# A change to a kernel

A Trainium2 kernel in Tile for eight cores. Each change is traced through the code before it is run; then its result is given, and at the end why.

## The inputs

From the reference program:

~~~python
kernel_name = 'mk_seq_preln_d1_jaxref_r8_515cb0'
~~~

The reference program's inputs, by name, type and shape, before any split over the cores:

~~~text
L0_attn_x: bfloat16 [8, 512, 256]
L0_attn_Wq: bfloat16 [256, 256]
L0_attn_bq: bfloat16 [256]
L0_attn_Wk: bfloat16 [64, 256]
L0_attn_bk: bfloat16 [64]
L0_attn_Wv: bfloat16 [64, 256]
L0_attn_bv: bfloat16 [64]
L0_attn_Wo: bfloat16 [256, 256]
L0_attn_bo: bfloat16 [256]
L0_ffn_gate_w: bfloat16 [64, 256]
L0_ffn_gu_w: bfloat16 [64, 128, 256]
L0_ffn_dp_w: bfloat16 [64, 256, 64]
L0_ffn_sh_gate_w: bfloat16 [64, 256]
L0_ffn_sh_up_w: bfloat16 [64, 256]
L0_ffn_sh_down_w: bfloat16 [256, 64]
L0_ffn_sh_gate1_w: bfloat16 [1, 256]
~~~

## The kernel

This version passes the check below. Lines that stand in the diff are not repeated here, as marked.

~~~python
# ... lines 1 to 3 stand in the diff
import concourse.bass as bass
from concourse.libnrt import (
    PhysicalAddress,
    get_dma_mask_from_physical,
    logical_to_physical_core_id,
)
BF = mybir.dt.bfloat16
F32 = mybir.dt.float32
ACT = mybir.ActivationFunctionType
ALU = mybir.AluOpType
AX = mybir.AxisListType
ALL = ("core_a", "core_b", "hbm")
GROUPS = [list(range(8))]
T = 512
NEG = -1e30
def input_shard_spec():
    return {
        "L0_attn_x": (ALL, None, None),
        "L0_ffn_gu_w": (ALL, None, None),
        "L0_ffn_dp_w": (ALL, None, None),
# ... lines 24 to 366 stand in the diff
                root = logical_to_physical_core_id(base, arm.node_id_4, trn_type="TRN2")
# ... lines 368 to 378 stand in the diff
                    tot = 0
# ... lines 380 to 396 stand in the diff
~~~

## The check

Each version is built for the chip and then run in the instruction-level simulator with its race detector on. The run must end, and the outputs must be finite and agree with the reference within bounds. A version can fail by a data race, a semaphore race, a deadlock, NaN or inf, wrong values, a read of memory that it has not written, or a refusal by the build. The simulator fills memory that was never written with NaN and refuses most reads of bytes that still belong to an earlier tile. Tile gives a tile its slot at its first write; tiles of one tag take their slots in the order in which the code first writes them, while other ready work may be reordered; a deadlock over slots is found when the kernel is built.

## Change 1, to the kernel above

~~~diff
--- before.py
+++ after.py
@@ -1,3 +1,4 @@
+import contextlib
 import numpy as np
 import ml_dtypes
 from concourse import mybir
@@ -24,343 +25,441 @@
     }
 def _consts():
     ident = np.eye(128, dtype=np.float32)
+    r = np.arange(128)
+    perm = ((r[:, None] // 32 == r[None, :] // 32) & (r[:, None] % 16 == r[None, :] % 16)).astype(np.float32)
+    src = np.concatenate([np.arange(16), np.arange(8, 16), np.arange(0, 8)])
+    selq = np.zeros((128, 4, 2, 32), np.float32)
+    selk = np.zeros((128, 4, 32), np.float32)
+    for a in range(32):
+        for j in range(4):
+            selk[16 * j + src[a], j, a] = 1.0
+            for g in range(4):
+                if j < 2:
+                    selq[64 * j + 16 * g + src[a], g, j, a] = 1.0
+    mask_t = np.where(r[None, :] > r[:, None], NEG, 0.0)
+    mats = np.concatenate([ident, perm, selq.reshape(128, 256), selk.reshape(128, 128), mask_t, mask_t.T], 1)
     d = np.arange(8, dtype=np.float32)
     theta = (10000.0 ** (-2.0 * d / 16.0)).astype(np.float32)
     ang = np.arange(1, T + 1, dtype=np.float32)[None, :] * theta[:, None]
     cos = np.cos(ang)
     sin = np.sin(ang)
-    blk = np.concatenate([cos, cos, -sin, sin], 0)
-    cs = np.tile(blk, (4, 1))
-    r = np.arange(128)
-    perm = ((r[:, None] // 32 == r[None, :] // 32) & (r[:, None] % 16 == r[None, :] % 16)).astype(np.float32)
-    mask = np.where(r[None, :] > r[:, None], NEG, 0.0).astype(np.float32)
-    return np.concatenate([ident, perm, mask, cs], 1).astype(ml_dtypes.bfloat16)
+    cs = np.tile(np.concatenate([cos, cos, -sin, sin], 0), (4, 1))
+    b = ml_dtypes.bfloat16
+    return mats.astype(b), cs.astype(b)
 def kernel(tc, ins, outs):
     nc = tc.nc
-    x_d = ins["L0_attn_x"]
     out = outs[0]
-    cst = nc.inline_tensor(_consts(), name="kconsts")
-    import contextlib
+    mats_np, cs_np = _consts()
+    mats_d = nc.inline_tensor(mats_np, name="kmats")
+    cs_d = nc.inline_tensor(cs_np, name="kcs")
     with contextlib.ExitStack() as es:
         pool = es.enter_context(tc.tile_pool(name="sb", bufs=1))
         work = es.enter_context(tc.tile_pool(name="wk", bufs=3))
-        psum = es.enter_context(tc.tile_pool(name="ps", bufs=2, space=bass.MemoryType.PSUM))
+        psum = es.enter_context(tc.tile_pool(name="ps", bufs=1, space=bass.MemoryType.PSUM))
         dram = es.enter_context(tc.tile_pool(name="dr", bufs=1, space=bass.MemoryType.DRAM))
-        def mm_ps(shape, dt=F32):
-            return psum.tile(shape, dt, tag="mm", name="mm", bufs=2)
+        def ps_tile(tag, shape, dt=F32):
+            return psum.tile(shape, dt, tag=tag, name=tag, bufs={"gu": 4, "S": 2, "av": 1, "acc": 1}[tag])
         x = pool.tile([128, 4, 256], BF, name="x")
-        nc.sync.dma_start(out=x[:], in_=x_d.rearrange("o (c p) h -> p (o c) h", p=128))
-        C = pool.tile([128, 384 + T], BF, name="C")
-        nc.scalar.dma_start(out=C[:], in_=cst[:, :])
-        ident, perm, maskq, cs = C[:, 0:128], C[:, 128:256], C[:, 256:384], C[:, 384 : 384 + T]
-        wq_n = pool.tile([128, 4, 256], BF, name="wq_n")
-        wk_n = pool.tile([128, 256], BF, name="wk_n")
-        bqk = pool.tile([128, 5], BF, name="bqk")
-        wq_s = ins["L0_attn_Wq"].rearrange("(j g a) h -> j a g h", j=4, g=4)
-        wk_s = ins["L0_attn_Wk"].rearrange("(j a) h -> j a h", j=4)
-        bq_s = ins["L0_attn_bq"].rearrange("(j g a) -> j a g", j=4, g=4)
-        bk_s = ins["L0_attn_bk"].rearrange("(j a) -> j a", j=4)
-        for j in range(4):
-            for d0, s0, n in ((0, 0, 16), (16, 8, 8), (24, 0, 8)):
-                e = nc.sync if j % 2 == 0 else nc.scalar
-                b = 32 * j + d0
-                e.dma_start(out=wq_n[b : b + n], in_=wq_s[j, s0 : s0 + n])
-                e.dma_start(out=wk_n[b : b + n], in_=wk_s[j, s0 : s0 + n])
-                e.dma_start(out=bqk[b : b + n, 0:4], in_=bq_s[j, s0 : s0 + n])
-                e.dma_start(out=bqk[b : b + n, 4:5], in_=bk_s[j, s0 : s0 + n].unsqueeze(1))
+        xs = ins["L0_attn_x"].rearrange("o (c p) h -> p (o c) h", p=128)
+        mats = pool.tile([128, 896], BF, name="mats")
+        wq_n = pool.tile([128, 2, 256], BF, name="wq_n")
+        wkv_n = pool.tile([64, 2, 256], BF, name="wkv_n")
+        b_n = pool.tile([128, 3], BF, name="b_n")
+        cs = pool.tile([128, T], BF, name="cs")
         gu_n = pool.tile([128, 8, 256], BF, name="gu_n")
-        nc.sync.dma_start(out=gu_n[:], in_=ins["L0_ffn_gu_w"].rearrange("e i h -> i e h"))
         dp_n = pool.tile([128, 2, 8, 64], BF, name="dp_n")
+        wo_n = pool.tile([128, 2, 256], BF, name="wo_n")
+        gt_n = pool.tile([65, 256], BF, name="gt_n")
+        sh_n = pool.tile([128, 256], BF, name="sh_n")
+        sd_n = pool.tile([128, 2, 64], BF, name="sd_n")
+        bvb = pool.tile([128, 64], BF, name="bvb")
+        bob = pool.tile([128, 256], BF, name="bob")
+        gus = ins["L0_ffn_gu_w"].rearrange("e i h -> i e h")
+        nc.sync.dma_start(out=x[:], in_=xs)
+        nc.scalar.dma_start(out=mats[:], in_=mats_d[:, :])
+        nc.sync.dma_start(out=gu_n[:, 0:4], in_=gus[:, 0:4])
+        nc.scalar.dma_start(out=wq_n[:], in_=ins["L0_attn_Wq"].rearrange("(c p) h -> p c h", p=128))
+        nc.sync.dma_start(out=gu_n[:, 4:8], in_=gus[:, 4:8])
+        nc.scalar.dma_start(out=wkv_n[:, 0], in_=ins["L0_attn_Wk"][:, :])
+        nc.scalar.dma_start(out=wkv_n[:, 1], in_=ins["L0_attn_Wv"][:, :])
         for ht in range(2):
-            nc.scalar.dma_start(
+            nc.sync.dma_start(
                 out=dp_n[:, ht], in_=ins["L0_ffn_dp_w"][:, 128 * ht : 128 * ht + 128].rearrange("e p i -> p e i")
             )
-        wv_n = pool.tile([64, 256], BF, name="wv_n")
-        nc.sync.dma_start(out=wv_n[:], in_=ins["L0_attn_Wv"][:, :])
-        wo_n = pool.tile([128, 2, 256], BF, name="wo_n")
+        nc.scalar.dma_start(out=cs[:], in_=cs_d[:, :])
+        nc.gpsimd.dma_start(out=b_n[:, 0:2], in_=ins["L0_attn_bq"].rearrange("(c p) -> p c", p=128))
+        nc.gpsimd.dma_start(out=b_n[0:64, 2:3], in_=ins["L0_attn_bk"][:].unsqueeze(1))
+        nc.gpsimd.dma_start(out=bvb[:], in_=ins["L0_attn_bv"][:].partition_broadcast(128))
         nc.sync.dma_start(out=wo_n[:], in_=ins["L0_attn_Wo"].rearrange("(c p) h -> p c h", p=128))
-        gt_n = pool.tile([65, 256], BF, name="gt_n")
-        nc.scalar.dma_start(out=gt_n[0:64], in_=ins["L0_ffn_gate_w"][:, :])
-        nc.scalar.dma_start(out=gt_n[64:65], in_=ins["L0_ffn_sh_gate1_w"][:, :])
-        sh_n = pool.tile([128, 256], BF, name="sh_n")
+        nc.sync.dma_start(out=bob[:], in_=ins["L0_attn_bo"][:].partition_broadcast(128))
+        nc.sync.dma_start(out=gt_n[0:64], in_=ins["L0_ffn_gate_w"][:, :])
+        nc.sync.dma_start(out=gt_n[64:65], in_=ins["L0_ffn_sh_gate1_w"][:, :])
         nc.sync.dma_start(out=sh_n[0:64], in_=ins["L0_ffn_sh_gate_w"][:, :])
         nc.sync.dma_start(out=sh_n[64:128], in_=ins["L0_ffn_sh_up_w"][:, :])
-        sd_n = pool.tile([128, 2, 64], BF, name="sd_n")
-        nc.scalar.dma_start(out=sd_n[:], in_=ins["L0_ffn_sh_down_w"].rearrange("(two p) i -> p two i", two=2))
-        bvb = pool.tile([128, 64], BF, name="bvb")
-        nc.scalar.dma_start(out=bvb[:], in_=ins["L0_attn_bv"][:].partition_broadcast(128))
-        bob = pool.tile([128, 256], BF, name="bob")
-        nc.scalar.dma_start(out=bob[:], in_=ins["L0_attn_bo"][:].partition_broadcast(128))
+        nc.sync.dma_start(out=sd_n[:], in_=ins["L0_ffn_sh_down_w"].rearrange("(two p) i -> p two i", two=2))
         land = pool.tile([128, 8, 4, 256], BF, name="land")
-        nc.gpsimd.memset(land[:].rearrange("p a b c -> p (a b c)").bitcast(F32), 0.0)
+        nc.vector.memset(land[:].rearrange("p a b c -> p (a b c)").bitcast(F32), 0.0)
         mhalf = pool.tile([128, 1], F32, name="mhalf")
-        nc.vector.memset(mhalf[:], -0.5)
-        def layernorm(src, dst, eng_src_is_f32=False):
+        nc.gpsimd.memset(mhalf[:], -0.5)
+        va = pool.tile([128, 4, 4, 17], BF, name="va")
+        nc.gpsimd.memset(va[:, :, :, 16:17], 1.0)
+        ident = mats[:, 0:128]
+        perm = mats[:, 128:256]
+        selq = mats[:, 256:512]
+        selk = mats[0:64, 512:640]
+        late_q = mats[:, 640:768]
+        late_k = mats[:, 768:896]
+        ones = pool.tile([128, 128], BF, name="ones")
+        nc.gpsimd.memset(ones[:], 1.0)
+        mps = [pool.tile([128, 516], BF, name=f"mp{i}") for i in range(2)]
+        for t in mps:
+            nc.gpsimd.memset(t[:], 0.0)
+        def transpose(dst_ps, src, k):
+            nc.tensor.transpose(dst_ps, src, ident[0:k, 0:k])
+        wg_m = [pool.tile([128, 1024], BF, name=f"wg_m{i}") for i in range(2)]
+        wd_m = pool.tile([128, 1024], BF, name="wd_m")
+        wg = [pool.tile([128, 8, 1024], BF, name=f"wg{i}") for i in range(2)]
+        wd = pool.tile([128, 8, 1024], BF, name="wd")
+        cc = es.enter_context(
+            tc.collective(replica_groups=GROUPS, shared_outs=[wg[0][:], wg[1][:], wd[:], land[:]], sems=7)
+        )
+        def bcast(k, dst, src):
+            inc = cc.remote_dma_broadcast_einops(dst[:], src[:], remote_sem=cc.sems[k], repeat="R p f -> S p R f")
+            cc.wait_inc(cc.sems[k], inc, acquire=[dst[:]])
+        def prep_gu(half):
+            ps = ps_tile("gu", [128, 2, 2, 2, 2, 64], BF)
+            for prl in range(2):
+                for kt in range(2):
+                    for e2 in range(2):
+                        transpose(ps[:, prl, kt, :, e2, :], gu_n[:, 4 * half + 2 * prl + e2, kt * 128 : kt * 128 + 128], 128)
+            pf = ps[:].rearrange("p a b c d e -> p (a b c d e)")
+            nc.scalar.copy(wg_m[half][:, 0:512], pf[:, 0:512])
+            nc.vector.tensor_copy(wg_m[half][:, 512:1024], pf[:, 512:1024])
+            bcast(half, wg[half], wg_m[half])
+        def prep_dp():
+            ps = ps_tile("gu", [128, 4, 2, 128], BF)
+            for pr in range(4):
+                for tw in range(2):
+                    transpose(ps[:, pr, tw], dp_n[:, tw, 2 * pr : 2 * pr + 2].rearrange("p a b -> p (a b)"), 128)
+            pf = ps[:].rearrange("p a b c -> p (a b c)")
+            nc.scalar.copy(wd_m[:, 0:512], pf[:, 0:512])
+            nc.vector.tensor_copy(wd_m[:, 512:1024], pf[:, 512:1024])
+            bcast(2, wd, wd_m)
+        def layernorm(src, dst):
             st = work.tile([128, 6], F32, name="st")
             nc.vector.bn_stats(st[:], src)
             mv = work.tile([128, 2], F32, name="mv")
             nc.vector.bn_aggr(mv[:], st[:])
-            rs = work.tile([128, 1], F32, name="rs")
             ve = work.tile([128, 1], F32, name="ve")
             nc.vector.tensor_scalar(ve[:], mv[:, 1:2], 1e-5, None, ALU.add)
+            rs = work.tile([128, 1], F32, name="rs")
             nc.gpsimd.tensor_tensor(rs[:], ve[:], mhalf[:], ALU.pow)
             nc.vector.tensor_scalar(dst, src, mv[:, 0:1], rs[:], ALU.subtract, ALU.mult)
-        def transpose(dst_ps, src, k):
-            nc.tensor.transpose(dst_ps, src, ident[0:k, 0:k])
-        wmine = pool.tile([128, 3072], BF, name="wmine")
-        guT = wmine[:, 0:2048].rearrange("p (pr kt ty m) -> p pr kt ty m", pr=4, kt=2, ty=2)
-        for pr in range(4):
-            ps = mm_ps([128, 2, 2, 2, 64], BF)
-            for kt in range(2):
-                for e2 in range(2):
-                    transpose(
-                        ps[:, kt, e2].rearrange("p a b -> p (a b)"),
-                        gu_n[:, 2 * pr + e2, kt * 128 : (kt + 1) * 128],
-                        128,
-                    )
-            for kt in range(2):
-                dst = guT[:, pr, kt].rearrange("p ty (e2 m) -> p ty e2 m", e2=2)
-                nc.any.tensor_copy(dst, ps[:, kt].rearrange("p e2 ty m -> p ty e2 m"))
-        dpT = wmine[:, 2048:3072].rearrange("p (pr two h) -> p pr two h", pr=4, two=2)
-        for pr in range(4):
-            ps = mm_ps([128, 2, 128], BF)
-            for tw in range(2):
-                transpose(ps[:, tw], dp_n[:, tw, 2 * pr : 2 * pr + 2].rearrange("p a b -> p (a b)"), 128)
-            nc.any.tensor_copy(dpT[:, pr], ps[:])
-        wall = pool.tile([128, 8, 3072], BF, name="wall")
-        cc = es.enter_context(tc.collective(replica_groups=GROUPS, shared_outs=[wall[:], land[:]], sems=3))
-        inc = cc.remote_dma_broadcast_einops(wall[:], wmine[:], remote_sem=cc.sems[0], repeat="R p f -> S p R f")
-        cc.wait_inc(cc.sems[0], inc, acquire=[wall[:]])
-        wqT = pool.tile([128, 2, 5, 128], BF, name="wqT")
-        for kt in range(2):
-            ps = mm_ps([128, 5, 128], BF)
-            for g in range(4):
-                transpose(ps[:, g], wq_n[:, g, kt * 128 : (kt + 1) * 128], 128)
-            transpose(ps[:, 4], wk_n[:, kt * 128 : (kt + 1) * 128], 128)
-            nc.any.tensor_copy(wqT[:, kt], ps[:])
-        wvT = pool.tile([128, 2, 64], BF, name="wvT")
-        ps = mm_ps([128, 2, 64], BF)
-        for kt in range(2):
-            transpose(ps[:, kt], wv_n[:, kt * 128 : (kt + 1) * 128], 64)
-        nc.any.tensor_copy(wvT[:], ps[:])
-        woT = pool.tile([128, 2, 256], BF, name="woT")
-        ps = mm_ps([128, 2, 256], BF)
-        for kt in range(2):
-            for ot in range(2):
-                transpose(ps[:, kt, ot * 128 : (ot + 1) * 128], wo_n[:, ot, kt * 128 : (kt + 1) * 128], 128)
-        nc.any.tensor_copy(woT[:], ps[:])
-        gtT = pool.tile([128, 2, 66], BF, name="gtT")
-        shT = pool.tile([128, 2, 128], BF, name="shT")
-        sdT = pool.tile([64, 2, 128], BF, name="sdT")
-        ps = mm_ps([128, 2, 66], BF)
-        for kt in range(2):
-            transpose(ps[:, kt, 0:65], gt_n[:, kt * 128 : (kt + 1) * 128], 65)
-        nc.any.tensor_copy(gtT[:, :, 0:65], ps[:, :, 0:65])
-        ps = mm_ps([128, 2, 128], BF)
-        for kt in range(2):
-            transpose(ps[:, kt], sh_n[:, kt * 128 : (kt + 1) * 128], 128)
-        nc.any.tensor_copy(shT[:], ps[:])
-        ps = mm_ps([64, 2, 128], BF)
-        for tw in range(2):
-            transpose(ps[:, tw], sd_n[:, tw], 128)
-        nc.any.tensor_copy(sdT[:], ps[:])
         xb = pool.tile([128, 4, 256], F32, name="xb")
         xhT = pool.tile([128, 2, T], BF, name="xhT")
-        for i in range(4):
+        def ln1(i):
             xh = work.tile([128, 256], BF, name="xh")
             layernorm(x[:, i], xh[:])
-            ps = mm_ps([128, 2, 128], BF)
+            ps = ps_tile("S", [128, 2, 128], BF)
             for kt in range(2):
                 transpose(ps[:, kt], xh[:, kt * 128 : (kt + 1) * 128], 128)
-            nc.any.tensor_copy(xhT[:, :, i * 128 : (i + 1) * 128], ps[:])
-            nc.gpsimd.tensor_tensor(xb[:, i], x[:, i], bob[:], ALU.add)
+            nc.scalar.copy(xhT[:, :, i * 128 : (i + 1) * 128], ps[:])
+        wqT = pool.tile([128, 2, 4, 128], BF, name="wqT")
+        wkvT = pool.tile([128, 2, 192], BF, name="wkvT")
+        bqk = pool.tile([128, 5], F32, name="bqk")
+        def prep_qkv():
+            for kt in range(2):
+                ps = ps_tile("S", [128, 4, 2, 64])
+                for ot in range(2):
+                    nc.tensor.matmul(
+                        ps[:, :, ot], wq_n[:, ot, kt * 128 : kt * 128 + 128], selq, start=True, stop=True,
+                        skip_group_check=True,
+                    )
+                wf = wqT[:, kt].rearrange("p a b -> p (a b)")
+                pf = ps[:].rearrange("p a b c -> p (a b c)")
+                if kt == 0:
+                    nc.scalar.copy(wf, pf)
+                else:
+                    nc.vector.tensor_copy(wf, pf)
+            ps = ps_tile("av", [128, 2, 192])
+            for kt in range(2):
+                sl = slice(kt * 128, kt * 128 + 128)
+                nc.tensor.matmul(ps[:, kt, 0:128], wkv_n[:, 0, sl], selk, start=True, stop=True, skip_group_check=True)
+                nc.tensor.matmul(
+                    ps[:, kt, 128:192], wkv_n[:, 1, sl], ident[0:64, 0:64], start=True, stop=True, skip_group_check=True
+                )
+            nc.scalar.copy(wkvT[:], ps[:])
+            ps = ps_tile("acc", [128, 5])
+            for g in range(4):
+                for ot in range(2):
+                    nc.tensor.matmul(
+                        ps[64 * ot : 64 * ot + 64, g : g + 1], selq[:, 64 * g : 64 * g + 64], b_n[:, ot : ot + 1],
+                        start=True, stop=True, skip_group_check=True,
+                    )
+            nc.tensor.matmul(ps[:, 4:5], selk, b_n[0:64, 2:3], start=True, stop=True, skip_group_check=True)
+            nc.vector.tensor_copy(bqk[:], ps[:])
         qT = pool.tile([128, 4, T], BF, name="qT")
         kT = pool.tile([128, T], BF, name="kT")
-        for g in [4, 0, 1, 2, 3]:
-            ps = mm_ps([128, T])
+        def qkv(t0, t1):
+            n = t1 - t0
+            sl = slice(t0, t1)
+            ps = ps_tile("S", [128, n])
             for kt in range(2):
-                nc.tensor.matmul(ps[:], wqT[:, kt, g], xhT[:, kt], start=kt == 0, stop=kt == 1)
-            if g < 4:
-                nc.vector.scalar_tensor_tensor(qT[:, g], ps[:], bqk[:, g : g + 1], cs, ALU.add, ALU.mult)
-            else:
-                k32 = work.tile([128, T], BF, name="k32")
-                nc.vector.scalar_tensor_tensor(k32[:], ps[:], bqk[:, 4:5], cs, ALU.add, ALU.mult)
-                ps2 = mm_ps([128, T])
-                nc.tensor.matmul(ps2[:], perm, k32[:], start=True, stop=True)
-                nc.scalar.copy(kT[:], ps2[:])
-        va = pool.tile([128, 4, 4, 17], BF, name="va")
-        nc.vector.memset(va[:, :, :, 16:17], 1.0)
-        for i in range(4):
-            ps = mm_ps([128, 64])
+                nc.tensor.matmul(ps[:], wkvT[:, kt, 0:128], xhT[:, kt, sl], start=kt == 0, stop=kt == 1)
+            k32 = work.tile([128, 384], BF, name="k32")
+            nc.vector.scalar_tensor_tensor(k32[:, 0:n], ps[:], bqk[:, 4:5], cs[:, sl], ALU.add, ALU.mult)
+            for g in range(4):
+                pq = ps_tile("gu", [128, n])
+                for kt in range(2):
+                    nc.tensor.matmul(pq[:], wqT[:, kt, g], xhT[:, kt, sl], start=kt == 0, stop=kt == 1)
+                nc.vector.scalar_tensor_tensor(qT[:, g, sl], pq[:], bqk[:, g : g + 1], cs[:, sl], ALU.add, ALU.mult)
+            ps2 = ps_tile("S", [128, n])
+            nc.tensor.matmul(ps2[:], perm, k32[:, 0:n], start=True, stop=True)
+            nc.scalar.copy(kT[:, sl], ps2[:])
+            for i in range(t0 // 128, t1 // 128):
+                pv = ps_tile("S", [128, 64])
+                for kt in range(2):
+                    nc.tensor.matmul(
+                        pv[:], xhT[:, kt, i * 128 : (i + 1) * 128], wkvT[:, kt, 128:192], start=kt == 0, stop=kt == 1
+                    )
+                nc.vector.tensor_tensor(
+                    va[:, i, :, 0:16],
+                    pv[:].rearrange("p (j d) -> p j d", j=4),
+                    bvb[:].rearrange("p (j d) -> p j d", j=4),
+                    ALU.add,
+                )
+        wsm = pool.tile([128, 2, 450], BF, name="wsm")
+        sdT = pool.tile([64, 256], BF, name="sdT")
+        def prep_small():
+            ps = ps_tile("acc", [128, 2, 450], BF)
             for kt in range(2):
-                nc.tensor.matmul(ps[:], xhT[:, kt, i * 128 : (i + 1) * 128], wvT[:, kt], start=kt == 0, stop=kt == 1)
-            nc.vector.tensor_tensor(
-                va[:, i, :, 0:16],
-                ps[:].rearrange("p (j d) -> p j d", j=4),
-                bvb[:].rearrange("p (j d) -> p j d", j=4),
-                ALU.add,
+                sl = slice(kt * 128, (kt + 1) * 128)
+                for ot in range(2):
+                    transpose(ps[:, kt, ot * 128 : (ot + 1) * 128], wo_n[:, ot, sl], 128)
+                transpose(ps[:, kt, 256:384], sh_n[:, sl], 128)
+                transpose(ps[:, kt, 384:449], gt_n[:, sl], 65)
+            nc.scalar.copy(wsm[:, :, 0:449], ps[:, :, 0:449])
+            ps = ps_tile("S", [64, 2, 128], BF)
+            for tw in range(2):
+                transpose(ps[:, tw], sd_n[:, tw], 128)
+            nc.vector.tensor_copy(sdT[:], ps[:].rearrange("p a b -> p (a b)"))
+        woT = wsm[:, :, 0:256]
+        shT = wsm[:, :, 256:384]
+        gtT = wsm[:, :, 384:449]
+        avs = {}
+        def attention(i):
+            q_sl = slice(i * 128, (i + 1) * 128)
+            L = (i + 1) * 128
+            nh = (4, 2, 1, 1)[i]
+            mx = work.tile([128, 16], F32, name="mx", bufs=2)
+            for h0 in range(0, 16, nh):
+                S = ps_tile("S", [128, nh, L])
+                for h in range(nh):
+                    g, j = divmod(h0 + h, 4)
+                    rows = slice(32 * j, 32 * j + 32)
+                    nc.tensor.matmul(
+                        S[:, h], qT[rows, g, q_sl], kT[rows, 0:L], start=h == 0, stop=False, skip_group_check=True
+                    )
+                for J in range(4):
+                    rows = slice(32 * J, 32 * J + 32)
+                    nc.tensor.matmul(
+                        S[:, :, i * 128 + 32 * J : i * 128 + 32 * J + 32], late_k[rows],
+                        ident[rows, rows].unsqueeze(1).to_broadcast([32, nh, 32]),
+                        start=False, stop=J == 3, skip_group_check=True,
+                    )
+                nc.vector.tensor_reduce(mx[:, h0 : h0 + nh], S[:], AX.X, ALU.max)
+                yield
+            mp = mps[i % 2]
+            nc.vector.tensor_scalar(
+                mp[:].rearrange("p (g r) -> p g r", r=129)[:, :, 0:128:32],
+                mx[:].rearrange("p (g j) -> p g j", g=4), -1.0, None, ALU.mult,
             )
-        def attention_tile(i, av):
-            n = (i + 1) * 128
+            pm = ps_tile("S", [128, 4, 128], BF)
             for g in range(4):
-                for jp in range(2):
-                    S = psum.tile([128, 2, 512], F32, tag="big", name="S", bufs=2)
-                    for jl in range(2):
-                        j = 2 * jp + jl
-                        nc.tensor.matmul(
-                            S[:, jl, 0:n],
-                            qT[32 * j : 32 * j + 32, g, i * 128 : (i + 1) * 128],
-                            kT[32 * j : 32 * j + 32, 0:n],
-                            start=True,
-                            stop=True,
-                        )
-                    dg = S[:, :, i * 128 : n]
-                    nc.vector.tensor_tensor(dg, dg, maskq.unsqueeze(1).to_broadcast([128, 2, 128]), ALU.add)
-                    nm = work.tile([128, 2], F32, name="nm")
-                    nc.vector.tensor_reduce(nm[:], S[:, :, 0:n], AX.X, ALU.max)
-                    nb = work.tile([128, 2], F32, name="nb")
-                    nc.vector.tensor_scalar(nb[:], nm[:], -0.25, None, ALU.mult)
-                    P = work.tile([128, 2, 512], BF, name="P")
-                    for jl in range(2):
-                        nc.scalar.activation(P[:, jl, 0:n], S[:, jl, 0:n], ACT.Exp, bias=nb[:, jl : jl + 1], scale=0.25)
-                    for jl in range(2):
-                        j = 2 * jp + jl
-                        h = 4 * j + g
-                        pt = mm_ps([128, 4, 128], BF)
-                        for kt in range(i + 1):
-                            transpose(pt[:, kt], P[:, jl, kt * 128 : (kt + 1) * 128], 128)
-                        PT = work.tile([128, 4, 128], BF, name="PT")
-                        nc.vector.tensor_copy(PT[:, 0 : i + 1], pt[:, 0 : i + 1])
-                        for kt in range(i + 1):
+                transpose(pm[:, g], mp[:, g * 128 : (g + 1) * 128], 128)
+            mR = work.tile([128, 4, 128], BF, name="mR", bufs=2)
+            nc.scalar.copy(mR[:], pm[:])
+            yield
+            av = ps_tile("av", [128, 16, 17])
+            avs[i] = av
+            PT = work.tile([128, 4, 4, 4, 128], BF, name="PT", bufs=2)
+            def weigh(kt, j):
+                for g in range(4):
+                    nc.tensor.matmul(
+                        av[:, 4 * j + g], PT[:, kt, j, g], va[:, kt, j],
+                        start=(kt == i and j == 0 and g == 0), stop=(kt == 0), skip_group_check=True,
+                    )
+            prev = None
+            for kt in range(i, -1, -1):
+                for j in range(4):
+                    S = ps_tile("S", [128, 4, 128])
+                    rows = slice(32 * j, 32 * j + 32)
+                    nc.tensor.matmul(
+                        S[:], kT[rows, kt * 128 : (kt + 1) * 128], qT[rows, :, q_sl],
+                        start=True, stop=False, skip_group_check=True,
+                    )
+                    nc.tensor.matmul(
+                        S[:], ones[rows], mR[rows], start=False, stop=kt != i, skip_group_check=True,
+                    )
+                    if kt == i:
+                        for J in range(4):
+                            rows = slice(32 * J, 32 * J + 32)
                             nc.tensor.matmul(
-                                av[:, h],
-                                PT[:, kt],
-                                va[:, kt, j],
-                                start=(g == 0 and j == 0 and kt == 0),
-                                stop=(kt == i),
-                                skip_group_check=True,
+                                S[:, :, rows], late_q[rows], ident[rows, rows].unsqueeze(1).to_broadcast([32, 4, 32]),
+                                start=False, stop=J == 3, skip_group_check=True,
                             )
+                    nc.scalar.activation(PT[:, kt, j], S[:], ACT.Exp, scale=0.25)
+                    if prev:
+                        weigh(*prev)
+                    prev = (kt, j)
+                    yield
+            weigh(*prev)
         x1 = pool.tile([128, 4, 256], F32, name="x1")
         x2T = pool.tile([128, 2, T], BF, name="x2T")
-        wTd = dram.tile([66, T], BF, name="wTd")
-        wT = pool.tile([66, T], BF, name="wT")
-        def post_tile(i, av):
+        wTd = dram.tile([4, 66, 128], BF, name="wTd")
+        wb = {}
+        def post(i, wscale):
+            av = avs[i]
             rl = work.tile([128, 16], F32, name="rl")
             nc.vector.reciprocal(rl[:], av[:, :, 16])
             y = work.tile([128, 16, 16], BF, name="y")
             nc.vector.tensor_tensor(y[:], av[:, :, 0:16], rl[:].unsqueeze(2).to_broadcast([128, 16, 16]), ALU.mult)
-            pt = mm_ps([128, 2, 128], BF)
+            pt = ps_tile("S", [128, 2, 128], BF)
             yf = y[:].rearrange("p a b -> p (a b)")
             for c in range(2):
                 transpose(pt[:, c], yf[:, c * 128 : (c + 1) * 128], 128)
             yT = work.tile([128, 2, 128], BF, name="yT")
-            nc.any.tensor_copy(yT[:], pt[:])
-            po = mm_ps([128, 256])
+            nc.scalar.copy(yT[:], pt[:])
+            yield
+            po = ps_tile("S", [128, 256])
             for c in range(2):
                 nc.tensor.matmul(po[:], yT[:, c], woT[:, c], start=c == 0, stop=c == 1)
             nc.vector.tensor_tensor(x1[:, i], po[:], xb[:, i], ALU.add)
             xh = work.tile([128, 256], BF, name="xh")
             layernorm(x1[:, i], xh[:])
-            pt = mm_ps([128, 2, 128], BF)
+            yield
+            pt = ps_tile("S", [128, 2, 128], BF)
             for c in range(2):
                 transpose(pt[:, c], xh[:, c * 128 : (c + 1) * 128], 128)
-            nc.any.tensor_copy(x2T[:, :, i * 128 : (i + 1) * 128], pt[:])
-            pl = mm_ps([128, 66])
+            nc.scalar.copy(x2T[:, :, i * 128 : (i + 1) * 128], pt[:])
+            yield
+            pl = ps_tile("S", [128, 65])
             for c in range(2):
-                nc.tensor.matmul(
-                    pl[:, 0:65], x2T[:, c, i * 128 : (i + 1) * 128], gtT[:, c, 0:65], start=c == 0, stop=c == 1
-                )
+                nc.tensor.matmul(pl[:], x2T[:, c, i * 128 : (i + 1) * 128], gtT[:, c], start=c == 0, stop=c == 1)
             lg = work.tile([128, 65], F32, name="lg")
-            nc.vector.tensor_copy(lg[:], pl[:, 0:65])
+            nc.vector.tensor_copy(lg[:], pl[:])
+            yield
             m8 = work.tile([128, 8], F32, name="m8")
             nc.vector.max(m8[:], lg[:, 0:64])
             nb = work.tile([128, 1], F32, name="nb1")
             nc.vector.tensor_scalar(nb[:], m8[:, 0:1], -1.0, None, ALU.mult)
             ex = work.tile([128, 64], F32, name="ex")
             nc.scalar.activation(ex[:], lg[:, 0:64], ACT.Exp, bias=nb[:], scale=1.0)
+            sg = work.tile([128, 1], F32, name="sg")
+            nc.scalar.activation(sg[:], lg[:, 64:65], ACT.Exp, scale=-1.0)
             mr = work.tile([128, 64], F32, name="mr")
             nc.vector.match_replace(mr[:], m8[:], lg[:, 0:64], 3e38)
             sel = work.tile([128, 64], F32, name="sel")
-            sm = work.tile([128, 1], F32, name="sm")
-            nc.vector.scalar_tensor_tensor(sel[:], mr[:], 3e38, ex[:], ALU.is_ge, ALU.mult, accum_out=sm[:])
-            rsm = work.tile([128, 1], F32, name="rsm")
+            sm = work.tile([128, 2], F32, name="sm")
+            nc.vector.scalar_tensor_tensor(sel[:], mr[:], 3e38, ex[:], ALU.is_ge, ALU.mult, accum_out=sm[:, 0:1])
+            nc.vector.tensor_scalar(sm[:, 1:2], sg[:], 1.0, None, ALU.add)
+            rsm = work.tile([128, 2], F32, name="rsm")
             nc.vector.reciprocal(rsm[:], sm[:])
-            w = work.tile([128, 66], BF, name="w")
-            nc.vector.tensor_scalar(w[:, 0:64], sel[:], rsm[:], None, ALU.mult)
-            sg = work.tile([128, 1], F32, name="sg")
-            nc.scalar.activation(sg[:], lg[:, 64:65], ACT.Exp, scale=-1.0)
-            nc.vector.tensor_scalar(sg[:], sg[:], 1.0, None, ALU.add)
-            with nc.allow_low_precision(reason="gate in bf16"):
-                nc.vector.reciprocal(w[:, 64:65], sg[:])
-            pw = mm_ps([66, 128], BF)
-            nc.tensor.transpose(pw[0:65], w[:, 0:65], ident)
-            nc.vector.tensor_copy(wT[0:65, i * 128 : (i + 1) * 128], pw[0:65])
-        NT = 256
-        wb = pool.tile([128, 32, T], BF, name="wb")
-        wbs = pool.tile([64, T], BF, name="wbs")
-        def spread_w(hf):
-            sl = slice(hf * NT, (hf + 1) * NT)
-            nc.sync.dma_start(out=wTd[0:65, sl], in_=wT[0:65, sl])
-            src = wTd[0:64, sl].rearrange("(pr two) t -> two pr t", two=2)
+            w = work.tile([128, 65], BF, name="w")
+            nc.vector.tensor_scalar(
+                w[:, 0:64].rearrange("p (e2 pr) -> p pr e2", e2=2),
+                sel[:].rearrange("p (pr e2) -> p pr e2", e2=2),
+                rsm[:, 0:1], wscale, ALU.mult, ALU.mult,
+            )
+            nc.vector.tensor_scalar(w[:, 64:65], rsm[:, 1:2], wscale, None, ALU.mult)
+            yield
+            pw = ps_tile("S", [65, 128], BF)
+            nc.tensor.transpose(pw[:], w[:], ident)
+            wT = work.tile([65, 128], BF, name="wT")
+            nc.scalar.copy(wT[:], pw[:])
+            nc.sync.dma_start(out=wTd[i, 0:65], in_=wT[:])
+            wbi = work.tile([128, 32, 128], BF, name="wb", bufs=2)
+            wbs = work.tile([64, 128], BF, name="wbs", bufs=2)
+            wb[i] = (wbi, wbs)
             for e2 in range(2):
-                e = nc.sync if e2 == 0 else nc.scalar
-                e.dma_start(out=wb[64 * e2 : 64 * e2 + 64, :, sl], in_=src[e2].partition_broadcast(64))
-            nc.sync.dma_start(out=wbs[:, sl], in_=wTd[64, sl].partition_broadcast(64))
+                nc.sync.dma_start(
+                    out=wbi[64 * e2 : 64 * e2 + 64].rearrange("p a b -> p (a b)"),
+                    in_=wTd[i, 32 * e2 : 32 * e2 + 32].rearrange("a b -> (a b)").partition_broadcast(64),
+                )
+            nc.sync.dma_start(out=wbs[:], in_=wTd[i, 64].partition_broadcast(64))
         res = pool.tile([128, 4, 256], BF, name="res")
-        def experts(hf):
-            sl = slice(hf * NT, (hf + 1) * NT)
-            acc = psum.tile([128, 2, 256], F32, tag="acc", name="acc", bufs=1)
-            for pg in range(17):
-                gu = psum.tile([128, 2, 2, NT], F32, tag="big", name="gu", bufs=2)
-                if pg < 16:
-                    for ty in range(2):
-                        for pp in range(2):
-                            pr = 2 * pg + pp
-                            lw = wall[:, pr // 4, 0:2048].rearrange("p (pr kt ty m) -> p pr kt ty m", pr=4, kt=2, ty=2)
-                            for kt in range(2):
-                                nc.tensor.matmul(
-                                    gu[:, ty, pp], lw[:, pr % 4, kt, ty], x2T[:, kt, sl], start=kt == 0, stop=kt == 1
-                                )
-                    P, n = 128, 2
-                    wt = wb[:, 2 * pg : 2 * pg + 2, sl]
+        def experts(i, tanh):
+            sl = slice(i * 128, (i + 1) * 128)
+            wbi, wbs = wb[i]
+            acc = ps_tile("acc", [128, 256])
+            groups = [(8, 0)] + [(rp, h) for h in range(2) for rp in range(4)]
+            pend = []
+            def down(gi, t3):
+                rp, h = groups[gi]
+                P, n = (64, 1) if rp == 8 else (128, 4)
+                for q in range(n):
+                    if rp == 8:
+                        rw = sdT[:]
+                    else:
+                        r, pr = 2 * rp + q // 2, 2 * h + q % 2
+                        rw = wd[:, r, 256 * pr : 256 * pr + 256]
+                    nc.tensor.matmul(
+                        acc[:], t3[0:P, q], rw, start=(gi == 0 and q == 0), stop=(gi == 8 and q == n - 1),
+                        skip_group_check=True,
+                    )
+            for gi, (rp, h) in enumerate(groups):
+                shared = rp == 8
+                P, n = (64, 1) if shared else (128, 4)
+                bank = []
+                for ty in range(2):
+                    ps = ps_tile("gu", [128, 4, 128])
+                    bank.append(ps)
+                    for q in range(n):
+                        for kt in range(2):
+                            if shared:
+                                lw = shT[:, kt, ty * 64 : ty * 64 + 64]
+                            else:
+                                r, prl = 2 * rp + q // 2, q % 2
+                                o = ((prl * 2 + kt) * 2 + ty) * 128
+                                lw = wg[h][:, r, o : o + 128]
+                            nc.tensor.matmul(
+                                ps[0:P, q], lw, x2T[:, kt, sl], start=kt == 0, stop=kt == 1, skip_group_check=True
+                            )
+                gp, up = bank[0][0:P, 0:n], bank[1][0:P, 0:n]
+                if shared:
+                    wt = wbs[:].unsqueeze(1)
+                    view = lambda t: t[0:P, 0:n]
                 else:
-                    for ty in range(2):
-                        for kt in range(2):
-                            nc.tensor.matmul(
-                                gu[0:64, ty, 0],
-                                shT[:, kt, ty * 64 : ty * 64 + 64],
-                                x2T[:, kt, sl],
-                                start=kt == 0,
-                                stop=kt == 1,
-                            )
-                    P, n = 64, 1
-                    wt = wbs[:, sl].unsqueeze(1)
-                s = work.tile([128, 2, NT], BF, name="s")
-                nc.scalar.activation(s[0:P, 0:n], gu[0:P, 0, 0:n], ACT.Silu)
-                t2 = work.tile([128, 2, NT], BF, name="t2")
-                nc.vector.tensor_tensor(t2[0:P, 0:n], s[0:P, 0:n], gu[0:P, 1, 0:n], ALU.mult)
-                t3 = work.tile([128, 2, NT], BF, name="t3")
-                nc.vector.tensor_tensor(t3[0:P, 0:n], t2[0:P, 0:n], wt, ALU.mult)
-                for pp in range(n):
-                    pr = 2 * pg + pp
-                    for tt in range(2):
-                        if pg < 16:
-                            rw = wall[:, pr // 4, 2048 + 256 * (pr % 4) : 2048 + 256 * (pr % 4) + 256]
-                        else:
-                            rw = sdT[:].rearrange("p a b -> p (a b)")
-                        nc.tensor.matmul(
-                            acc[:, tt],
-                            t3[0:P, pp, tt * 128 : (tt + 1) * 128],
-                            rw,
-                            start=(pg == 0 and pp == 0 and tt == 0),
-                            stop=(pg == 16),
-                            skip_group_check=True,
-                        )
-            nc.vector.tensor_tensor(res[:, 2 * hf : 2 * hf + 2], acc[:], x1[:, 2 * hf : 2 * hf + 2], ALU.add)
-        def send(hf):
-            tt = slice(2 * hf, 2 * hf + 2)
-            ov = out.rearrange("b (c p) h -> p b c h", p=128)
-            recv = cc.sems[1 + hf]
+                    wt = wbi[:].rearrange("p (r h q) t -> p r h q t", r=8, h=2)[:, 2 * rp : 2 * rp + 2, h]
+                    view = lambda t: t[:].rearrange("p (a b) t -> p a b t", a=2)
+                t2 = work.tile([128, 4, 128], BF, name="t2", bufs=3)
+                t3 = work.tile([128, 4, 128], BF, name="t3", bufs=4)
+                s = work.tile([128, 4, 128], BF, name="s", bufs=4)
+                u = work.tile([128, 4, 128], BF, name="u", bufs=3)
+                if tanh:
+                    th = work.tile([128, 4, 128], BF, name="th", bufs=3)
+                    nc.scalar.activation(th[0:P, 0:n], gp, ACT.Tanh, scale=0.5)
+                    nc.vector.scalar_tensor_tensor(s[0:P, 0:n], th[0:P, 0:n], 1.0, gp, ALU.add, ALU.mult)
+                    if gi % 2:
+                        nc.vector.tensor_tensor(t2[0:P, 0:n], s[0:P, 0:n], up, ALU.mult)
+                    else:
+                        nc.scalar.copy(u[0:P, 0:n], up)
+                        nc.vector.tensor_tensor(t2[0:P, 0:n], s[0:P, 0:n], u[0:P, 0:n], ALU.mult)
+                    nc.gpsimd.tensor_tensor(view(t3), view(t2), wt, ALU.mult)
+                else:
+                    nc.scalar.activation(s[0:P, 0:n], gp, ACT.Silu)
+                    nc.vector.tensor_tensor(t2[0:P, 0:n], s[0:P, 0:n], up, ALU.mult)
+                    nc.vector.tensor_tensor(view(t3), view(t2), wt, ALU.mult)
+                pend.append((gi, t3))
+                if len(pend) > 2:
+                    down(*pend.pop(0))
+                yield
+            for p in pend:
+                down(*p)
+            nc.vector.tensor_tensor(res[:, i], acc[:], x1[:, i], ALU.add)
+        ov = out.rearrange("b (c p) h -> p b c h", p=128)
+        def send(i):
+            recv = cc.sems[3 + i]
             for arm in tc.SwitchCoreId([mybir.EngineType.Pool], n=128):
                 lg = arm.logical
                 base, me = lg - lg % 8, lg % 8
@@ -368,11 +467,7 @@
                 pa = PhysicalAddress.from_phys(root, node_id=arm.node_id_4)
                 if me != 0:
                     cc.remote_dma(
-                        land[:, me, tt].rearrange("p a b -> p (a b)"),
-                        res[:, tt].rearrange("p a b -> p (a b)"),
-                        remote_sem=recv,
-                        pid=pa.pnc,
-                        routing_id=pa.rid,
+                        land[:, me, i], res[:, i], remote_sem=recv, pid=pa.pnc, routing_id=pa.rid,
                         dma_engine_mask=get_dma_mask_from_physical(arm.pa.phys, root),
                     )
                 else:
@@ -380,17 +475,48 @@
                     for r in range(1, 8):
                         ph = logical_to_physical_core_id(base + r, arm.node_id_4, trn_type="TRN2")
                         tot += bin(get_dma_mask_from_physical(ph, root)).count("1")
-                    cc.wait_inc(recv, tot, acquire=[land[:]])
-            nc.sync.dma_start(out=ov[:, 0, tt], in_=res[:, tt])
-            for c in range(2):
-                e = nc.sync if c == 0 else nc.scalar
-                e.dma_start(out=ov[:, 1:8, 2 * hf + c], in_=land[:, 1:8, 2 * hf + c])
+                    cc.wait_inc(recv, tot, acquire=[land[:, :, i]])
+            nc.sync.dma_start(out=ov[:, 0, i], in_=res[:, i])
+            nc.sync.dma_start(out=ov[:, 1:8, i], in_=land[:, 1:8, i])
+        def run(*gens):
+            for _ in mix(*gens):
+                pass
+        def seq(*gens):
+            for g in gens:
+                yield from g
+        def mix(main, other=(), per=1.0):
+            other = iter(other)
+            due = 0.0
+            for _ in main:
+                due += per
+                while due >= 1.0:
+                    due -= 1.0
+                    next(other, None)
+                yield
+        prep_gu(0)
+        ln1(0)
+        prep_qkv()
+        prep_gu(1)
+        qkv(0, 128)
+        prep_dp()
+        for i in range(1, 4):
+            ln1(i)
+        prep_small()
         for i in range(4):
-            av = psum.tile([128, 16, 17], F32, tag="av", name="av", bufs=1)
-            attention_tile(i, av)
-            post_tile(i, av)
-            if i % 2 == 1:
-                spread_w(i // 2)
-        for hf in range(2):
-            experts(hf)
-            send(hf)
+            nc.gpsimd.tensor_tensor(xb[:, i], x[:, i], bob[:], ALU.add)
+        run(attention(0))
+        qkv(128, 512)
+        a1 = attention(1)
+        run(post(0, 0.5), a1, 3)
+        run(a1)
+        rest = seq(attention(2), post(2, 1.0), attention(3), post(3, 1.0))
+        run(post(1, 0.5), rest, 3)
+        run(experts(0, True), rest, 3)
+        send(0)
+        run(experts(1, True), rest, 4)
+        run(rest)
+        send(1)
+        run(experts(2, False))
+        send(2)
+        run(experts(3, False))
+        send(3)
~~~

### Trace

1. The hunks, in order.
- `_consts` now returns two arrays: `mats`, 128+128+256+128+128+128 = 896 columns, and `cs`, 512 columns.
- Pools: PSUM tags `gu` 4, `S` 2, `av` 1, `acc` 1. Loads move among queues, and `wq_n`, `wkv_n`, `b_n` load unpermuted.
- Collective: `wall` becomes `wg[0]`, `wg[1]`, `wd`, with 7 semaphores.
- Weight preparation: selection matmuls replace permuted loads.
- Attention: max pass, then a transposed score pass. The mask is added by 32-row matmuls instead of VectorE.
- `post`: router weights per tile, layout `(e2 pr)`, scaled by `wscale`.
- `experts`: per 128 tokens, nine groups, with a tanh form.
- `send`: per tile, semaphores 3 to 6.
- The driver interleaves generators.

2. Do the selection matrices reproduce the old row order? Wq row is 64j+16g+a. Block `ot` holds j=2ot and 2ot+1. `selq[64 * j + 16 * g + src[a], g, j, a]` with j<2 picks local row 64j+16g+src[a]. The output column is (g, ot, 32j+a), so partition 64ot+32j+a is global head group 2ot+j. `src` is 0..15, 8..15, 0..7, the old three copies. `selk` uses 16j+src[a]. The bias matmuls write partitions 64ot to 64ot+63 of column g, and column 4 through `selk`. `b_n[0:64, 2:3]` reads only the rows loaded. The order agrees.

3. PSUM space: 4+2+1+1 = 8 banks. `gu` in `prep_gu` is 1024 bf16, 2048 B; `acc` in `prep_small` is 900 bf16, 1800 B; the largest `av`, in `prep_qkv`, is 384 fp32, 1536 B; the largest `S` is 512 fp32. Each fits one bank. The gate transpose writes 65 two-byte elements, an odd count, and the Trainium skill's PSUM page says the half-word after the last is zeroed. That is column 449, padding never read: `wsm[:, :, 0:449]`.

4. Are the broadcast weights indexed alike on both sides? `prep_gu` writes (prl, kt, ty, e2, m), and the reader's `o = ((prl * 2 + kt) * 2 + ty) * 128` matches. `wd` at 256·pr with pr = 2h+q%2 matches (pr, tw, p). Router rows (e2 pr) with pr = 4r+2h+q match `"p (r h q) t"`. First trip (8,0) is the shared expert with `start` at q=0; trip (0,0) reads ranks 0 and 1; the last, (3,1), reads ranks 6 and 7, pairs 2 and 3, and stops at q=3. All 32 pairs appear once.

5. Tanh form: s = (tanh(g/2)+1)·g = 2·silu(g). Tiles 0 and 1 call `post` with 0.5, including `w[:, 64:65]`; tiles 2 and 3 use 1.0 and Silu. `sm` has both columns written before `reciprocal`. The values agree.

6. Does the max subtraction select the right row? `mp` receives −max at 129g+32j. Slice g starts at 128g, so the local column is g+32j. After transposition row 32j+g is nonzero only in slice g, and `ones[rows]` sums 32 rows to −max of (g, j). The rest of `mp` was zeroed by the memset. Rounding of the max is shared by numerator and denominator.

7. Mask values. Pass one gives out[q, 32J+n] = `late_k`[32J+n, q], which is NEG when key > query. Pass two gives `late_q`[32J+n, k], NEG when key > query. Both signs hold.

8. Slots. `av` for tile 1 needs tile 0's reads, which `post(0, ...)` traces in its first segment, before `a1` advances that far. For the rest, `post(1)` has 5 yields and 15 steps; `experts(0)` has 9 yields and 27, reaching 42. `attention(2)` takes 16+1+12 = 29 and `post(2)` 5, so `wb` of tile 2 is first written while `experts(0)` is still being traced. With `bufs=2` it must await the release of `wb[0]` by trips 7 and 8. Those trips need nothing from `wb[2]`, so no cycle forms. No `S` tile is held over a yield. `t3` has four slots for two pending plus the current one.

9. Semaphores: three broadcasts use 0 to 2, four sends use `cc.sems[3 + i]`, up to 6. Each has one wait. `land[:, me, i]` is written and `land[:, :, i]` acquired before the output copy; the semantics of the acquire are in unseen code. `land` is zeroed before the collective.

10. Row tiles and banks in pass one. For i=0, `nh` is 4 and L is 128, so `S` is [128,4,128], one bank. The loop issues
`nc.tensor.matmul(S[:, h], qT[rows, g, q_sl], kT[rows, 0:L], start=h == 0, ...)` with `rows = slice(32 * j, 32 * j + 32)`.
At h=0,1,2,3 the operands start at partitions 0, 32, 64, 96: four row tiles, all writing the same bank, all four quadrants. What orders them? The earlier code put `S[:, jl, 0:n]` of two j in separate 2 KiB banks, so adjacent row tiles never shared one. Here no other engine's instruction stands between the four.
The TensorE page says MATMULs in different row groups run concurrently, starts about 4 ns apart. The PSUM page says different row tiles may not access one bank at once, that software must synchronise them, and that such writes raised a collision at four or more fp32 columns. Tile supplies only queue order between two TensorE instructions, which is not enough across row tiles. Nothing in the printed lines closes this.

11. The mask loop repeats it: `late_k[rows]` for J=0..3 writes `S[:, :, i * 128 + 32 * J : ...]`, four row tiles in one bank, and they also add onto elements the row-tile-j score matmuls have just written. For i=3, `nh` is 1: tile j, then J=0,1,2,3, into one bank of 512 columns. Pass two with kt == i does the same with `late_q[rows]` after `kT[rows]` and `ones[rows]`. At kt < i the two matmuls share row tile j and are in order.

12. Accumulation bits by themselves: `start=h == 0` clears the bank, later heads overwrite where bits are clear, masks add. This is right only if the writes land in order.

13. Operand form: `transpose(ps[:, prl, kt, :, e2, :], ...)` has a [128,2,64] output against 128 columns, and `ps[:, :, ot]` is [128,4,64] against 256. Element counts match; whether the builder wants equal ranks is not shown. SBUF growth is moderate: `wg` and `wd` 48 KiB, `land` 16, `PT` 32, `wb` 16.

14. Weighing: layouts, mask values, slots and semaphores close. The open fault is step 10, met first in `attention(0)`: concurrent TensorE writes from different row tiles into one PSUM bank, unordered on every tile. The rank question in step 13 is a lesser build risk. A pass remains possible if the race detector treats TensorE's queue order as sufficient. The forecast is a PSUM bank conflict.

Verdict before the run: it fails with a data race (chance of passing: 36 in 100).

### Result

The version failed with a data race.

~~~text
concourse.bass_interp.WorkerRaceCondition: Worker process crashed during simulation: 3 (exit code 1), 7 (exit code 1), 8 (exit code 1)
Worker 3 raised bass_rust.PsumBankConflict: PSUM bank conflict (core 2): PE WRITE(S_340) and the earlier PE WRITE(S_340) both use PSUM bank 4, partitions 0-31, and nothing orders them: the earlier instruction is PE instruction #146 and engine PE is only synchronized with PE instructions through #140. PSUM collision: two Tensor Engine matmuls from different row tiles (stationary operands at SBUF partitions 0 and 32, tiling mode 32x128) write the same PSUM bank quadrant (partitions 0-127 and 0-127) without ordering. The PE array runs different row tiles of one tiling mode concurrently; on trn2 t [cut]
Prior Instruction I-341 :  PE Matmult wait:S[Activation_88]>=11 out=[dt.float32@S_340_set:[[512, 128], [1, 128]]] in=[dt.bfloat16@kT_166_set:[[512, 32], [1, 128]], dt.bfloat16@qT_165_set:[[2048, 32], [1, 128]]] start_tensor_calc=True stop_tensor_calc=False tile_size=(32, 128) tile_position=(0, 0) ldweights=False  layer=timed_kernel
Current Instruction I-342 :  PE Matmult out=[dt.float32@S_340_set+128:[[512, 128], [1, 128]]] in=[dt.bfloat16@kT_166_set+16384:[[512, 32], [1, 128]], dt.bfloat16@qT_165_set+65536:[[2048, 32], [1, 128]]] start_tensor_calc=False stop_tensor_calc=False tile_size=(32, 128) tile_position=(32, 0) ldweights=False  layer=timed_kernel
Prior Instruction Traceback:
File "kernel.py", line 507, in kernel
run(attention(0))
File "kernel.py", line 482, in run
for _ in mix(*gens):
File "kernel.py", line 490, in mix
for _ in main:
File "kernel.py", line 260, in attention
nc.tensor.matmul(
~~~

## Trying a fix

Steps 10 and 11 found this fault: I-341 and I-342, the j=0 and j=1 scores of `attention(0)`, write `S_340` in bank 4 from row tiles 0 and 32. The message is cut after "on trn2 t". Both mask loops repeat the slip, so all three places need mending.

~~~diff
--- before.py
+++ after.py
@@ -255,18 +255,17 @@
             for h0 in range(0, 16, nh):
                 S = ps_tile("S", [128, nh, L])
+                j, g0 = divmod(h0, 4)
+                rows = slice(32 * j, 32 * j + 32)
                 for h in range(nh):
-                    g, j = divmod(h0 + h, 4)
-                    rows = slice(32 * j, 32 * j + 32)
-                    nc.tensor.matmul(
-                        S[:, h], qT[rows, g, q_sl], kT[rows, 0:L], start=h == 0, stop=False, skip_group_check=True
-                    )
-                for J in range(4):
-                    rows = slice(32 * J, 32 * J + 32)
-                    nc.tensor.matmul(
-                        S[:, :, i * 128 + 32 * J : i * 128 + 32 * J + 32], late_k[rows],
-                        ident[rows, rows].unsqueeze(1).to_broadcast([32, nh, 32]),
-                        start=False, stop=J == 3, skip_group_check=True,
-                    )
-                nc.vector.tensor_reduce(mx[:, h0 : h0 + nh], S[:], AX.X, ALU.max)
+                    nc.tensor.matmul(
+                        S[:, h], qT[rows, g0 + h, q_sl], kT[rows, 0:L], start=h == 0, stop=False, skip_group_check=True
+                    )
+                nc.tensor.matmul(
+                    S[:, :, i * 128 : L], late_k, ident.unsqueeze(1).to_broadcast([128, nh, 128]),
+                    start=False, stop=True, skip_group_check=True,
+                )
+                nc.vector.tensor_reduce(
+                    mx[:].rearrange("p (g j) -> p j g", g=4)[:, j, g0 : g0 + nh], S[:], AX.X, ALU.max
+                )
                 yield
             mp = mps[i % 2]
@@ -303,10 +302,8 @@
                     )
                     if kt == i:
-                        for J in range(4):
-                            rows = slice(32 * J, 32 * J + 32)
-                            nc.tensor.matmul(
-                                S[:, :, rows], late_q[rows], ident[rows, rows].unsqueeze(1).to_broadcast([32, 4, 32]),
-                                start=False, stop=J == 3, skip_group_check=True,
-                            )
+                        nc.tensor.matmul(
+                            S[:], late_q, ident.unsqueeze(1).to_broadcast([128, 4, 128]),
+                            start=False, stop=True, skip_group_check=True,
+                        )
                     nc.scalar.activation(PT[:, kt, j], S[:], ACT.Exp, scale=0.25)
                     if prev:
~~~

Each score tile now holds heads of one j, hence one row tile, and the mask is one 128-row matmul in another tiling mode; the unchanged kernel already mixes 64 and 128 rows in `acc`. At most 512 columns are written, and `mx` keeps its (g, j) order. The risk is that the detector objects to a 32-row write followed by a 128-row one, or that a fault after `attention(0)` was hidden. A pass is somewhat more likely. Chance of passing: 69 in 100.

The patched version passed the check.

The run confirms that the detector accepts one row tile per score bank followed by a 128-row mask matmul, with outputs within bounds; the patched version was not run on a chip. The patch cures the fault by removing the competing row tiles. It gives up the 32-row form of the mask, but keeps the mask on TensorE and the packed heads. Neither mask hunk was tested alone, so the need for each is not proven by a run.

## Why change 1 failed

The rule stands in the message and on the Trainium skill's PSUM page: row tiles of one tiling mode run concurrently, and software must order their writes to one bank and quadrant. Before the change the two heads of a tile had a bank each, and the mask was a VectorE add, which Tile orders against TensorE. A 128-row matmul after 32-row ones is another tiling mode, outside that rule.

A chip would be harmed: the PSUM page measured error 1004 for such writes at four or more fp32 columns, and each score matmul here writes at least 128.

The trace in hindsight. The forecast was right. Step 10 decided it and holds: it found four operand start partitions, one bank and nothing but queue order between the writes.

Step 13's sizes are right, but it lists them as growth: `wall` already took 48 KiB, `land` is unchanged at 16, and `wb` falls from 32 KiB to 16.

The results settle two doubts. Step 14's "if the race detector treats TensorE's queue order as sufficient" is answered: it does not across row tiles of one tiling mode that write the same bank and quadrant. Step 13's rank question did not stop the build, since a program was simulated. Step 9 left the acquire to unseen code; the later reads and writes of the named buffers on that core wait for the count.

Step 11's conflicts in the `J` loops were never reported by a run, since the failing run stopped before them; the patched version lacks those loops.

To carry over. When a change packs several TensorE matmuls with fewer than 128 contraction rows into one PSUM bank, list the start partition of each stationary operand: different row tiles of one tiling mode must not write the same bank and quadrant without an explicit ordering, because queue order is not enough.
